# A change to a kernel

A Trainium2 kernel in Tile for eight cores. Each change is traced through the code before it is run; then its result is given, and at the end why.

## The inputs

From the reference program:

~~~python
kernel_name = 'mk_seq_postln_d1_jaxref_r4_0ffbc5'
_drawn_inputs = setup_float32
def setup_float32(seed: int=0):
    np.random.seed(seed)
    _w = jnp.asarray
    def _L0_attn_setup():
        import math
        import jax, jax.numpy as jnp
        import numpy as np
        NUM_HEAD = 16
        EMB = 512
        HEAD_DIM = EMB // NUM_HEAD
        B, T = (2, 512)
        def get_slopes(n):
            start = 2 ** (-2 ** (-(math.log2(n) - 3)))
            return np.array([start * start ** i for i in range(n)], dtype=np.float32)
        key = jax.random.key(0)
        ks = jax.random.split(key, 5)
        x = jax.random.normal(ks[0], (B, T, EMB), jnp.float32)
        def w(k, scale=0.02):
            return jax.random.normal(k, (EMB, EMB), jnp.float32) * scale
        return {'x': x, 'Wq': w(ks[1]), 'bq': jnp.zeros((EMB,), jnp.float32), 'Wk': w(ks[2]), 'bk': jnp.zeros((EMB,), jnp.float32), 'Wv': w(ks[3]), 'bv': jnp.zeros((EMB,), jnp.float32), 'Wo': w(ks[4], scale=0.02 / math.sqrt(24)), 'bo': jnp.zeros((EMB,), jnp.float32)}
    _L0_attn_in = _L0_attn_setup()
    def _L0_ffn_setup():
        import jax, jax.numpy as jnp
        import numpy as np
        D_MODEL = 512
        D_FF = 2048
        N_EXPERTS = 4
        B, S = (2, 512)
        key = jax.random.key(0)
        ks = jax.random.split(key, 6)
        scale = 0.02
        return {'hidden_states': jax.random.normal(ks[0], (B, S, D_MODEL), dtype=jnp.float32), 'Wr': jax.random.normal(ks[1], (D_MODEL, N_EXPERTS), dtype=jnp.float32) * scale, 'br': jnp.zeros((N_EXPERTS,), dtype=jnp.float32), 'Wg': jax.random.normal(ks[2], (N_EXPERTS, D_MODEL, D_FF), dtype=jnp.float32) * scale, 'Wu': jax.random.normal(ks[3], (N_EXPERTS, D_MODEL, D_FF), dtype=jnp.float32) * scale, 'Wd': jax.random.normal(ks[4], (N_EXPERTS, D_FF, D_MODEL), dtype=jnp.float32) * scale}
    _L0_ffn_in = _L0_ffn_setup()
    _d = {'L0_attn_x': _L0_attn_in['x'], 'L0_attn_Wq': _L0_attn_in['Wq'], 'L0_attn_bq': _L0_attn_in['bq'], 'L0_attn_Wk': _L0_attn_in['Wk'], 'L0_attn_bk': _L0_attn_in['bk'], 'L0_attn_Wv': _L0_attn_in['Wv'], 'L0_attn_bv': _L0_attn_in['bv'], 'L0_attn_Wo': _L0_attn_in['Wo'], 'L0_attn_bo': _L0_attn_in['bo'], 'L0_ffn_Wr': _L0_ffn_in['Wr'], 'L0_ffn_br': _L0_ffn_in['br'], 'L0_ffn_Wg': _L0_ffn_in['Wg'], 'L0_ffn_Wu': _L0_ffn_in['Wu'], 'L0_ffn_Wd': _L0_ffn_in['Wd']}
    _x0 = _d['L0_attn_x']
    _d['L0_attn_x'] = jax.random.normal(jax.random.fold_in(jax.random.key(0), 1), (4, 512, 512), dtype=_x0.dtype)
    del _x0
    return _d
def setup_float32(seed=0):
    import zlib
    import numpy as np
    out = dict(_drawn_inputs(seed))
    spreads = {'L0_attn_bq': (0.0, 0.8),
     'L0_attn_bk': (0.0, 0.8),
     'L0_attn_bv': (0.0, 0.8),
     'L0_attn_bo': (0.0, 0.1),
     'L0_ffn_br': (0.0, 0.394)}
    factors = {'L0_attn_Wq': 8.0, 'L0_attn_Wk': 8.0, 'L0_attn_Wv': 4.601, 'L0_attn_Wo': 3.733}
    for name, (base, spread) in spreads.items():
        noise = np.random.default_rng([zlib.crc32(name.encode()), seed]).standard_normal(out[name].shape)
        drawn = base * np.exp(spread * noise) if base else spread * noise
        out[name] = jnp.asarray(drawn.astype(out[name].dtype))
    for name, factor in factors.items():
        out[name] = (out[name] * factor).astype(out[name].dtype)
    return out
def setup_inputs():
    return {k: jnp.asarray(v).astype(jnp.bfloat16) for k, v in setup_float32(0).items()}
~~~

## The kernel

This version passes the check below.

~~~python
import math
import numpy as np
import ml_dtypes
import concourse.bass as bass
from concourse import mybir
from concourse.libnrt import (
    PhysicalAddress,
    get_dma_mask_from_physical,
    logical_to_physical_core_id,
)
from concourse.kernels.custom_comms.operand import DstId, remote_transfer
BF = mybir.dt.bfloat16
F32 = mybir.dt.float32
I32 = mybir.dt.int32
I16 = mybir.dt.int16
ALU = mybir.AluOpType
ACTF = mybir.ActivationFunctionType
AX = mybir.AxisListType
NEG = -1e30
FILL = (0, 0, 0, 0)
SLOPES = np.array([2.0 ** (-0.5 * (h + 1)) for h in range(16)], dtype=np.float32)
def input_shard_spec():
    return {
        "L0_attn_x": (("core_a", "core_b"), None, None),
        "L0_ffn_Wg": (None, None, "hbm"),
        "L0_ffn_Wu": (None, None, "hbm"),
        "L0_ffn_Wd": (None, "hbm", None),
    }
def _tile_of(c, t):
    return c if t == 0 else 3 - c
def _consts():
    base = np.zeros((2, 128, 768), np.float32)
    kaug = np.zeros((2, 128, 512), np.float32)
    p = np.arange(128)
    cm = np.zeros((2, 128, 256), np.float32)
    for c in range(2):
        order = [c, 1 - c, 3 - c, 2 + c]
        kpos = np.concatenate([t * 128 + p for t in order])
        for t, off, nk in ((0, 0, 256), (1, 256, 512)):
            q = _tile_of(c, t) * 128 + p
            k = kpos[:nk] if t == 0 else kpos.reshape(4, 128)[[0, 2, 1, 3]].reshape(-1)
            base[c, :, off : off + nk] = np.where(
                k[None, :] <= q[:, None], (k[None, :] - 256).astype(np.float32), NEG
            )
        ma = np.zeros(512)
        mb = np.zeros(512)
        if c == 0:
            ma[128:256] = NEG
        else:
            mb[384:512] = NEG
        for j in range(4):
            for r, v in enumerate((kpos - 256.0, np.ones(512), ma, mb)):
                kaug[c, 32 * j + r] = v
    tri = (p[:, None] < p[None, :]).astype(np.float32)
    e0 = np.zeros((128, 128))
    e0[0] = 1.0
    e01 = np.zeros((128, 128))
    e01[0:2] = 1.0
    offr = np.zeros((128, 8))
    offr[0] = np.tile([0.0, -512.0, 512.0, -1024.0], 2)
    offr[1] = np.tile([0.0, 1.0, 0.0, 1.0], 2)
    cst = np.concatenate([tri, np.ones((128, 128)), NEG * (p[:, None] > p[None, :]), e0, e01, offr], axis=1)
    fc = np.zeros((128, 64), np.float32)
    fc[:, 0:8] = np.tile([4.0, 3.0, 2.0, 1.0], 2)
    fc[:, 16:24] = np.tile([1.0, -1.0, 1.0, -1.0], 2)
    fc[:, 48] = -0.5
    for g in range(4):
        fc[:, 49 + g] = 1.0 / (math.sqrt(32.0) * SLOPES[4 * g + p // 32])
    fc[:, 24:32] = 128.0 * np.arange(8)[None, :] + p[:, None]
    iota = np.tile(np.arange(1024, dtype=np.int16)[None, :], (128, 1))
    b = ml_dtypes.bfloat16
    return base.astype(b), kaug.astype(b), cst.astype(b), fc, iota
def _phys(arm, r):
    return logical_to_physical_core_id(arm.logical - arm.logical % 8 + r, arm.node_id_4, trn_type="TRN2")
def _send(tcc, arm, jobs):
    transfers = []
    for r, mask, sem, src, dst in jobs:
        ph = _phys(arm, r)
        pa = PhysicalAddress.from_phys(ph)
        m = get_dma_mask_from_physical(arm.pa.phys, ph) & mask
        transfers.append(
            remote_transfer(
                dst_ids=[DstId(rid=pa.rid, pnc=pa.pnc)],
                dma_engine_mask=m,
                remote_sem=sem.sem,
                src=src,
                dst=dst,
            )
        )
    tcc.remote_dma_fused(transfers)
def kernel(tc, ins, outs):
    nc = tc.nc
    out = outs[0]
    x = ins["L0_attn_x"]
    Pool = mybir.EngineType.Pool
    ALL8 = [list(range(8))]
    d = {k.replace("L0_attn_", "").replace("L0_ffn_", ""): v for k, v in ins.items()}
    base_np, kaug_np, cst_np, fc_np, iota_np = _consts()
    base_d = nc.inline_tensor(base_np, name="c_base")
    kaug_d = nc.inline_tensor(kaug_np, name="c_kaug")
    ident_d = nc.inline_tensor(np.eye(128).astype(ml_dtypes.bfloat16), name="c_ident")
    cst_d = nc.inline_tensor(cst_np, name="c_cst")
    fc_d = nc.inline_tensor(fc_np, name="c_fc")
    iota_d = nc.inline_tensor(iota_np, name="c_iota")
    with tc.sbuf_pool(name="sb", bufs=1) as sb, tc.sbuf_pool(name="wk", bufs=2) as wk, tc.psum_pool(
        name="ps", bufs=1
    ) as ps, tc.manual_schedule(engines={mybir.EngineType.PE, mybir.EngineType.Activation, mybir.EngineType.DVE, mybir.EngineType.SP}):
        def S(shape, dt, name, tag=None):
            return sb.tile(shape, dt, name=name, tag=tag or name)
        rings = {}
        for tag, n in (("s", 2), ("t", 4), ("o", 2)):
            rings[tag] = [ps.tile([128, 512], F32, name=f"bank_{tag}{i}", tag=f"bank_{tag}{i}") for i in range(n)]
        def P(tag, dt=F32):
            bank = rings[tag].pop(0)
            rings[tag].append(bank)
            return bank if dt == F32 else bank[:].bitcast(BF)
        zt = S([128, 512], BF, "zt")
        nc.vector.memset(zt[:], 0.0)
        brow = S([128, 1032], BF, "brow")
        nc.vector.memset(brow[:], 0.0)
        def warm(n):
            for _ in range(n):
                bank = P("t")
                nc.tensor.matmul(bank[:], lhsT=zt[:, 0:128], rhs=zt[:], start=True, stop=True)
        for bank in rings["s"] + rings["o"] + rings["t"]:
            nc.tensor.matmul(bank[:], lhsT=zt[:, 0:128], rhs=zt[:], start=True, stop=True)
        ident_t = S([128, 128], BF, "ident")
        nc.scalar.dma_start(out=ident_t[:], in_=ident_d[:, :])
        ident = ident_t[:]
        wkk = S([128, 4, 512], BF, "wkk")
        nc.scalar.dma_start(out=wkk[:], in_=d["Wk"].rearrange("(k p) n -> p k n", p=128))
        wr = S([128, 4, 4], BF, "wr")
        pid_sp = nc.sync.partition_id()
        c = pid_sp % 2
        first_sp = pid_sp == 0
        xs = S([128, 2, 512], BF, "xs")
        for i, tl in enumerate((c, 3 - c)):
            nc.sync.dma_start(out=xs[:, i, :], in_=x[0, bass.ds(tl * 128, 128), :])
        bqk = S([128, 2, 4], BF, "bqk")
        nc.sync.dma_start(out=bqk[:, 1, :], in_=d["bk"].rearrange("(g p) -> p g", p=128))
        nc.sync.dma_start(out=bqk[:, 0, :], in_=d["bq"].rearrange("(g p) -> p g", p=128))
        fcs = S([128, 64], F32, "fcs")
        nc.scalar.dma_start(out=fcs[:], in_=fc_d[:, :])
        wq = S([128, 4, 512], BF, "wq")
        nc.sync.dma_start(out=wq[:], in_=d["Wq"].rearrange("(k p) n -> p k n", p=128))
        base = S([128, 768], BF, "base")
        nc.sync.dma_start(out=base[:], in_=base_d[bass.ds(c, 1), :, :].rearrange("o p n -> (o p) n"))
        wv = S([128, 4, 512], BF, "wv")
        nc.sync.dma_start(out=wv[:], in_=d["Wv"].rearrange("(k p) n -> p k n", p=128))
        cst = S([128, 648], BF, "cst")
        nc.sync.dma_start(out=cst[:], in_=cst_d[:, :])
        nc.gpsimd.dma_start(out=brow[0:1, 0:512], in_=d["bv"].rearrange("(o n) -> o n", o=1))
        qaugt = S([128, 4, 2, 128], BF, "qaugt")
        qaugm = [qaugt[:, g] for g in range(4)]
        kaug = S([128, 512], BF, "kaug")
        nc.sync.dma_start(out=kaug[:], in_=kaug_d[bass.ds(c, 1), :, :].rearrange("o p n -> (o p) n"))
        nc.gpsimd.dma_start(out=brow[0:1, 512:1024], in_=d["bo"].rearrange("(o n) -> o n", o=1))
        for i in range(2):
            nc.gpsimd.dma_start(
                out=brow[0:1, 1024 + 4 * i : 1028 + 4 * i], in_=d["br"].rearrange("(o n) -> o n", o=1)
            )
        nc.sync.dma_start(out=wr[:], in_=d["Wr"].rearrange("(k p) n -> p k n", p=128))
        KO = S([128, 4, 256], BF, "KO")
        KP = S([128, 4, 256], BF, "KP")
        XO = S([128, 2, 512], BF, "XO")
        gate = S([1, 64], BF, "gate")
        wo = S([128, 4, 512], BF, "wo")
        iota = S([128, 1024], I16, "iota")
        wg, wu, wd = [], [], []
        for e in range(4):
            wgu = S([128, 2, 4, 1024], BF, f"wgu{e}")
            wg.append(wgu[:, 0])
            wu.append(wgu[:, 1])
            wd.append(S([128, 8, 512], BF, f"wd{e}"))
        def load_gu(r, hf):
            for e in (2 * r, 2 * r + 1):
                for w, src in ((wg[e], d["Wg"]), (wu[e], d["Wu"])):
                    nc.sync.dma_start(
                        out=w[:, :, 512 * hf : 512 * hf + 512],
                        in_=src[e, :, 512 * hf : 512 * hf + 512].rearrange("(k p) n -> p k n", p=128),
                    )
        def load_d(r):
            for e in (2 * r, 2 * r + 1):
                nc.sync.dma_start(out=wd[e][:], in_=d["Wd"][e].rearrange("(f p) n -> p f n", p=128))
        def load_first():
            nc.sync.dma_start(out=gate[0:1, 0:32], in_=VP[0:1, 0, 0, 0:32])
            nc.sync.dma_start(out=wo[:], in_=d["Wo"].rearrange("(k p) n -> p k n", p=128))
            nc.sync.dma_start(out=iota[:], in_=iota_d[:, :])
            load_gu(0, 0)
            load_gu(1, 0)
            load_gu(0, 1)
        def load_second():
            nc.sync.dma_start(out=gate[0:1, 32:64], in_=XO[0:1, 0, 0:32])
            load_gu(1, 1)
            load_d(0)
            load_d(1)
        tri = cst[:, 0:128]
        ones = cst[:, 128:256]
        msk = cst[:, 256:384]
        e0 = cst[:, 384:512]
        e01 = cst[:, 512:640]
        offr = cst[:, 640:648]
        QTz = [S([128, 4, 256], BF, f"QTz{g}") for g in range(4)]
        for g in range(4):
            nc.vector.memset(QTz[g][:].rearrange("p j n -> p (j n)"), 0.0)
        nc.vector.memset(qaugt[:].rearrange("p g t n -> p (g t n)"), 0.0)
        nc.vector.memset(qaugt[:].rearrange("p g t (j n) -> p (g t j) n", n=32)[:, :, 0:1], 1.0)
        for t in range(2):
            nc.vector.memset(
                qaugt[:, :, t, :].rearrange("p g (j n) -> p g j n", n=32)[:, :, :, 2 + t : 3 + t], 1.0
            )
        bf32 = S([128, 2, 4], F32, "bf32")
        nc.vector.tensor_copy(out=bf32[:, 1, :], in_=bqk[:, 1, :])
        nc.vector.tensor_tensor(out=bf32[:, 0, :], in0=bqk[:, 0, :], in1=fcs[:, 49:53], op=ALU.mult)
        VO = S([128, 2, 16, 33], BF, "VO")
        VP = S([128, 2, 16, 33], BF, "VP")
        nc.vector.memset(VO[:, :, :, 32:33], 1.0)
        xT = S([128, 4, 256], BF, "xT")
        for half in range(2):
            pt = P("o", BF)
            for q in range(4):
                k, i = 2 * half + q // 2, q % 2
                nc.tensor.transpose(pt[:, 128 * q : 128 * q + 128], xs[:, i, 128 * k : 128 * k + 128], ident)
            dst = xT[:, 2 * half : 2 * half + 2, :].rearrange("p k n -> p (k n)")
            if half == 0:
                nc.scalar.copy(out=dst, in_=pt[:, 0:512])
            else:
                nc.vector.tensor_copy(out=dst, in_=pt[:, 0:512])
        QT = [S([128, 256], BF, f"QT{g}") for g in range(4)]
        def kblk(g, sl):
            return (KP if sl % 2 else KO)[:, g, 128 * (sl // 2) : 128 * (sl // 2) + 128]
        def vblk(sl, h):
            return (VP if sl % 2 else VO)[:, sl // 2, h, :]
        def kproj(g):
            pk = P("t")
            for k in range(4):
                nc.tensor.matmul(
                    pk[:, 0:256], lhsT=wkk[:, k, 128 * g : 128 * g + 128], rhs=xT[:, k, :], start=k == 0, stop=k == 3
                )
            if g % 2 == 0:
                nc.scalar.activation(
                    out=KO[:, g, :], in_=pk[:, 0:256], func=ACTF.Identity, bias=bf32[:, 1, g : g + 1], scale=1.0
                )
            else:
                nc.vector.tensor_scalar(
                    out=KO[:, g, :], in0=pk[:, 0:256], scalar1=bf32[:, 1, g : g + 1], scalar2=None, op0=ALU.add
                )
        def qproj(g):
            pq = P("t")
            for k in range(4):
                nc.tensor.matmul(
                    pq[:, 0:256], lhsT=wq[:, k, 128 * g : 128 * g + 128], rhs=xT[:, k, :], start=k == 0, stop=k == 3
                )
            qb = bf32[:, 0, g : g + 1]
            qs = fcs[:, 49 + g : 50 + g]
            if g == 0:
                nc.vector.tensor_scalar(
                    out=QT[g][:], in0=pq[:, 0:256], scalar1=qs, scalar2=qb, op0=ALU.mult, op1=ALU.add
                )
                for j in range(4):
                    r = slice(32 * j, 32 * j + 32)
                    if j < 2:
                        nc.scalar.activation(
                            out=QTz[g][r, j, :], in_=pq[r, 0:256], func=ACTF.Identity, bias=bf32[r, 0, g : g + 1],
                            scale=fcs[r, 49 + g : 50 + g],
                        )
                    else:
                        nc.vector.tensor_copy(out=QTz[g][r, j, :], in_=QT[g][r, :])
            else:
                nc.scalar.activation(out=QT[g][:], in_=pq[:, 0:256], func=ACTF.Identity, bias=qb, scale=qs)
                for j in range(4):
                    r = slice(32 * j, 32 * j + 32)
                    nc.gpsimd.tensor_copy(out=QTz[g][r, j, :], in_=QT[g][r, :])
        def vproj(i):
            pv = P("t")
            for k in range(4):
                nc.tensor.matmul(
                    pv[:], lhsT=xT[:, k, 128 * i : 128 * i + 128], rhs=wv[:, k, :], start=k == 0, stop=False
                )
            nc.tensor.matmul(pv[:], lhsT=e0, rhs=brow[:, 0:512], start=False, stop=True)
            nc.scalar.copy(out=VO[:, i, :, 0:32], in_=pv[:].rearrange("p (h e) -> p h e", e=32))
        def smax(g, j, t):
            n, o = ((256, 0), (512, 256))[t]
            r = slice(32 * j, 32 * j + 32)
            pa = P("s")
            q = slice(128 * t, 128 * t + 128)
            m = n // 2
            lh = QTz[g][:, j, q]
            if FILL[g] and t == 0:
                nc.tensor.matmul(
                    pa[:, 0 : FILL[g]], lhsT=zt[:, 0:128], rhs=zt[:, 0 : FILL[g]], start=True, stop=True
                )
            for n2, kk in enumerate((KO, KP)):
                rh = kk[:, g, 0:m]
                nc.tensor.matmul(pa[:, m * n2 : m * n2 + m], lhsT=lh, rhs=rh, start=n2 == 0, stop=n2 == 1)
            junk = wk.tile([128, 512], BF, name="junk", tag="junk", bufs=4)
            nc.vector.tensor_tensor_reduce(
                out=junk[:, 0:n], in0=pa[:, 0:n], in1=base[:, o : o + n], scale=-1.0,
                scalar=3e38, op0=ALU.add, op1=ALU.min, accum_out=qaugm[g][:, t, 32 * j + 1 : 32 * j + 2],
            )
        qa = [None] * 4
        def augT(g):
            pt = P("o", BF)
            for t in range(2):
                nc.tensor.transpose(pt[:, 128 * t : 128 * t + 128], qaugm[g][:, t, :], ident)
            qa[g] = S([128, 256], BF, f"qa{g}")
            if g == 3:
                nc.vector.tensor_copy(out=qa[g][:], in_=pt[:, 0:256])
            else:
                nc.scalar.copy(out=qa[g][:], in_=pt[:, 0:256])
        EX = {}
        def expo_qk(g, u, banks, which):
            w = 256 if u == 0 else 128
            qs = slice(256 - w, 256)
            for b2 in range(2):
                bl = 2 * u + b2
                kb = slice(128 * bl, 128 * bl + 128)
                pairs = {"q": (QT[g], kblk(g, bl)), "a": (qa[g], kaug[:, kb])}
                for n in which:
                    src, lh = pairs[n]
                    for j in range(4):
                        r = slice(32 * j, 32 * j + 32)
                        nc.tensor.matmul(
                            banks[j][:, w * b2 : w * b2 + w], lhsT=lh[r], rhs=src[r, qs],
                            start=(b2 == 0 and n == "q"), stop=False,
                        )
        def expo_end(g, u, banks):
            for j in range(4):
                nc.tensor.matmul(banks[j][:, 0:128], lhsT=ident, rhs=msk, start=False, stop=True)
            for j in range(4):
                n = 512 if u == 0 else 256
                e = wk.tile([128, n], BF, name=f"e{u}", tag=f"e{u}", bufs=8)
                nc.scalar.activation(out=e[:], in_=banks[j][:, 0:n], func=ACTF.Exp, scale=float(SLOPES[4 * g + j]))
                EX[g, u, j] = e
        def expo(g, u, banks=None):
            banks = banks or [P("t") for _ in range(4)]
            expo_qk(g, u, banks, "qa")
            expo_end(g, u, banks)
        OT = S([128, 4, 2, 128], BF, "OT")
        ON = {}
        def pv(g, ts=(0, 1), po=None):
            po = po or P("o")
            pov = po[:, 0:264].rearrange("p (t j e) -> p t j e", t=2, e=33)
            for j in range(4):
                h = 4 * g + j
                e0, e1 = EX[g, 0, j], EX[g, 1, j]
                parts = (
                    ((e0[:, 0:128], 0), (e0[:, 256:384], 1)),
                    ((e0[:, 128:256], 0), (e0[:, 384:512], 1), (e1[:, 0:128], 2), (e1[:, 128:256], 3)),
                )
                for t in ts:
                    for n, (lh, bl) in enumerate(parts[t]):
                        nc.tensor.matmul(
                            pov[:, t, j, :], lhsT=lh, rhs=vblk(bl, h), start=n == 0, stop=n == len(parts[t]) - 1
                        )
            w = slice(ts[0], ts[-1] + 1)
            n = len(ts)
            rec = wk.tile([128, 2, 4, 1], F32, name="rec", tag="rec")
            nc.vector.reciprocal(out=rec[:, w], in_=pov[:, w, :, 32:33])
            on = wk.tile([128, 2, 4, 32], BF, name="on", tag="on")
            nc.vector.tensor_tensor(
                out=on[:, w], in0=pov[:, w, :, 0:32], in1=rec[:, w].to_broadcast([128, n, 4, 32]), op=ALU.mult
            )
            for t in ts:
                ON[g, t] = on
        def pvB(g, ts=(0, 1), pt=None):
            pt = P("o", BF) if pt is None else pt[:].bitcast(BF)
            for t in ts:
                nc.tensor.transpose(
                    pt[:, 128 * t : 128 * t + 128], ON[g, t][:, t].rearrange("p j e -> p (j e)"), ident
                )
            a, b = 128 * ts[0], 128 * ts[-1] + 128
            dst = OT[:, g].rearrange("p t n -> p (t n)")[:, a:b]
            if g < 2:
                nc.scalar.copy(out=dst, in_=pt[:, a:b])
            else:
                nc.vector.tensor_copy(out=dst, in_=pt[:, a:b])
        def inter(g, **others):
            for i in range(8):
                smax(g, i // 2, i % 2)
                for f in others.get(f"u{i}", ()):
                    f()
        L = lambda f, *a: (lambda: f(*a))
        s_all, t_all, o_all = list(rings["s"]), list(rings["t"]), list(rings["o"])
        rings["s"] = s_all + [o_all[1]]
        rings["o"] = [o_all[0]]
        t5 = []
        with tc.collective(
            replica_groups=ALL8, shared_outs=[KP[:], VP[:]], sems=3, alternate_barrier_sems=True
        ) as cc:
            for h2 in range(2):
                kproj(2 * h2)
                kproj(2 * h2 + 1)
                hs = slice(2 * h2, 2 * h2 + 2)
                for arm in tc.SwitchCoreId([Pool], n=512):
                    rank = arm.logical % 8
                    _send(cc, arm, [(rank ^ 1, 0xFFFF, cc.sems[h2], KO[:, hs], KP[:, hs])])
            cc.wait_inc(cc.sems[0], 16, acquire=[KP[:, 0:2]])
            cc.wait_inc(cc.sems[1], 16, acquire=[KP[:, 2:4]])
            qproj(0)
            def send_v():
                for arm in tc.SwitchCoreId([Pool], n=512):
                    rank = arm.logical % 8
                    _send(cc, arm, [(rank ^ 1, 0xFFFF, cc.sems[2], VO[:], VP[:])])
                cc.wait_inc(cc.sems[2], 16, acquire=[VP[:]])
            inter(0, u1=[L(qproj, 1)], u3=[L(vproj, 0)], u5=[L(qproj, 2)])
            inter(
                1, u0=[L(vproj, 1), send_v], u2=[L(augT, 0), lambda: rings["t"].extend(t5)],
                u3=[L(expo, 0, 0)], u5=[L(qproj, 3)],
            )
        load_first()
        for g in (2, 3):
            inter(
                g, u1=[L(expo, g - 2, 1)], u2=[L(augT, g - 1)], u4=[L(expo, g - 1, 0)], u5=[L(pv, g - 2)],
                u7=[L(pvB, g - 2)],
            )
        expo(2, 1)
        augT(3)
        rings["s"], rings["t"], rings["o"] = s_all, t_all, o_all
        s0, s1 = s_all
        o0, o1 = o_all
        t0, t1, t2, t3 = t_all
        b30 = [s0, s1, o1, t0]
        expo_qk(3, 0, b30, "q")
        expo_qk(3, 0, b30, "a")
        expo_end(3, 0, b30)
        expo(3, 1, [t1, t2, t3, o0])
        pv(2, po=s0)
        pw = {0: s1, 1: o1}
        def wo_start(t):
            nc.tensor.matmul(pw[t][:], lhsT=e0, rhs=brow[:, 512:1024], start=True, stop=False)
            nc.tensor.matmul(pw[t][:], lhsT=ident, rhs=xs[:, t, :], start=False, stop=False)
        def wo_mm(t, *gs):
            for g in gs:
                nc.tensor.matmul(pw[t][:], lhsT=OT[:, g, t, :], rhs=wo[:, g, :], start=False, stop=g == 3)
        wo_start(0)
        wo_mm(0, 0)
        wo_start(1)
        pvB(2, pt=t0)
        pv(3, (0,), po=s0)
        wo_mm(0, 1)
        wo_mm(1, 0)
        pv(3, (1,), po=t1)
        pvB(3, (0,), pt=t2)
        wo_mm(0, 2)
        wo_mm(1, 1)
        wo_mm(0, 3)
        pvB(3, (1,), pt=t3)
        wo_mm(1, 2)
        wo_mm(1, 3)
        def lst(r):
            st = wk.tile([128, 6], F32, name="st", tag="st")
            nc.vector.bn_stats(out=st[:], in_=r)
            return st
        def lrs(st):
            mv = wk.tile([128, 2], F32, name="mv", tag="mv")
            rs = wk.tile([128, 2], F32, name="rs", tag="rs")
            nc.vector.bn_aggr(out=mv[:], in_=st[:])
            nc.vector.tensor_scalar(out=rs[:, 1:2], in0=mv[:, 1:2], scalar1=1e-5, scalar2=None, op0=ALU.add)
            nc.gpsimd.tensor_tensor(out=rs[:, 0:1], in0=rs[:, 1:2], in1=fcs[:, 48:49], op=ALU.pow)
            return mv, rs
        def lapply(dst, r, mv, rs):
            nc.vector.tensor_scalar(
                out=dst, in0=r, scalar1=mv[:, 0:1], scalar2=rs[:, 0:1], op0=ALU.subtract, op1=ALU.mult
            )
        def lapply_act(dst, r, mv, rs):
            nb = wk.tile([128, 1], F32, name="nb", tag="nb")
            nc.vector.scalar_tensor_tensor(
                out=nb[:], in0=mv[:, 0:1], scalar=-1.0, in1=rs[:, 0:1], op0=ALU.mult, op1=ALU.mult
            )
            nc.scalar.activation(out=dst, in_=r, func=ACTF.Identity, bias=nb[:], scale=rs[:, 0:1])
        first_act = nc.scalar.partition_id() == 0
        x1 = S([128, 2, 512], BF, "x1")
        stA = lst(pw[0][:])
        mrA = lrs(stA)
        stB = lst(pw[1][:])
        warm(5)
        mx = S([128, 4, 1], F32, "mx")
        nmx = S([128, 2, 1], F32, "nmx")
        sc = S([128, 4, 4], F32, "sc")
        sm = S([128, 4, 1], F32, "sm")
        oh = S([128, 4, 4], F32, "oh")
        ohs = S([128, 4, 4], BF, "ohs")
        pj = S([128, 4, 4], F32, "pj")
        ps_ = S([128, 4, 1], F32, "ps_")
        ex = S([128, 2, 4], F32, "ex")
        tw = S([128, 2, 1], F32, "tw")
        cnt = S([1, 4], I32, "cnt")
        Pm = [S([128, 4, 512], BF, f"Pm{r}") for r in range(2)]
        XT = S([128, 4, 4, 128], BF, "XT", "wq")
        XPs = [x1[:, 0, :], x1[:, 1, :], XO[:, 0, :], XO[:, 1, :]]
        pl = P("o")
        pr = P("o")
        def ra(i, act):
            pt = P("t", BF)
            for k in range(4):
                nc.tensor.transpose(pt[:, 128 * k : 128 * k + 128], XPs[i][:, 128 * k : 128 * k + 128], ident)
            dst = XT[:, i].rearrange("p k n -> p (k n)")
            if act:
                nc.scalar.copy(out=dst, in_=pt[:, 0:512])
            else:
                nc.vector.tensor_copy(out=dst, in_=pt[:, 0:512])
        def rl(i):
            o = pl[:, 4 * i : 4 * i + 4]
            nc.tensor.matmul(o, lhsT=e0, rhs=brow[:, 1024:1028], start=True, stop=False)
            for k in range(4):
                nc.tensor.matmul(o, lhsT=XT[:, i, k, :], rhs=wr[:, k, :], start=False, stop=k == 3)
        def rb(*ii):
            plv = pl[:, 0:16].rearrange("p (i e) -> p i e", e=4)
            w = slice(ii[0], ii[-1] + 1)
            n = len(ii)
            nc.vector.tensor_reduce(out=mx[:, w], in_=plv[:, w], axis=AX.X, op=ALU.max)
            for i in ii:
                nc.vector.scalar_tensor_tensor(
                    out=sc[:, i, :], in0=plv[:, i, :], scalar=mx[:, i], in1=fcs[:, 0:4], op0=ALU.is_equal, op1=ALU.mult
                )
            nc.vector.tensor_reduce(out=sm[:, w], in_=sc[:, w], axis=AX.X, op=ALU.max)
            nc.vector.tensor_tensor(
                out=ohs[:, w], in0=sc[:, w], in1=sm[:, w].to_broadcast([128, n, 4]), op=ALU.is_equal
            )
            for i in ii:
                nc.vector.scalar_tensor_tensor(
                    out=oh[:, i, :], in0=sc[:, i, :], scalar=sm[:, i], in1=fcs[:, 16:20], op0=ALU.is_equal, op1=ALU.mult
                )
            for i in ii:
                if i < 2:
                    nc.vector.tensor_scalar(out=nmx[:, i], in0=mx[:, i], scalar1=-1.0, scalar2=None, op0=ALU.mult)
        def rc(i):
            o = pr[:, 4 * i : 4 * i + 4]
            nc.tensor.matmul(o, lhsT=e01, rhs=offr[:, 0:4], start=True, stop=False)
            for i2 in range(i):
                nc.tensor.matmul(o, lhsT=ones, rhs=ohs[:, i2, :], start=False, stop=False)
            nc.tensor.matmul(o, lhsT=tri, rhs=ohs[:, i, :], start=False, stop=True)
        def rd(i):
            nc.vector.tensor_tensor_reduce(
                out=pj[:, i, :], in0=pr[:, 4 * i : 4 * i + 4], in1=oh[:, i, :], scale=1.0, scalar=0.0,
                op0=ALU.mult, op1=ALU.add, accum_out=ps_[:, i],
            )
        def rp(i, r):
            nc.vector.tensor_scalar(
                out=Pm[r][:, i, :], in0=iota[:, 512 * r : 512 * r + 512], scalar1=ps_[:, i], scalar2=None,
                op0=ALU.is_equal,
            )
        with tc.collective(replica_groups=ALL8, shared_outs=[XO[:]], sems=2, alternate_barrier_sems=True) as cc:
            def send_x1(t):
                for arm in tc.SwitchCoreId([Pool], n=512):
                    rank = arm.logical % 8
                    _send(cc, arm, [(rank ^ 1, 0xFFFF, cc.sems[t], x1[:, t], XO[:, t])])
            lapply_act(x1[:, 0, :], pw[0][:], *mrA)
            send_x1(0)
            mrB = lrs(stB)
            lapply(x1[:, 1, :], pw[1][:], *mrB)
            send_x1(1)
            for t in range(2):
                cc.wait_inc(cc.sems[t], 16, acquire=[XO[:, t]])
        ra(0, True)
        ra(1, False)
        warm(1)
        ra(2, True)
        rl(0)
        rl(1)
        rb(0, 1)
        ra(3, True)
        warm(1)
        rl(2)
        rc(0)
        rc(1)
        rl(3)
        load_second()
        rb(2, 3)
        for i in range(2):
            nc.scalar.activation(
                out=ex[:, i, :], in_=pl[:, 4 * i : 4 * i + 4], func=ACTF.Exp, bias=nmx[:, i], accum_out=tw[:, i]
            )
        dum = S([128, 1], F32, "dum")
        nc.scalar.activation(out=dum[:], in_=fcs[:, 48:49], func=ACTF.Silu)
        warm(3)
        pc = P("t")
        for i in range(4):
            nc.tensor.matmul(pc[:, 0:4], lhsT=ones, rhs=ohs[:, i, :], start=i == 0, stop=i == 3)
        rc(2)
        rc(3)
        nc.vector.tensor_scalar(out=cnt[:], in0=pc[0:1, 0:4], scalar1=1.0, scalar2=None, op0=ALU.max)
        for i in range(4):
            rd(i)
        for i in range(4):
            rp(i, 0)
        nb4 = S([128, 8], F32, "nb4")
        nc.vector.tensor_copy(out=nb4[:, 0:4], in_=pc[:, 0:4])
        for i in range(4):
            rp(i, 1)
        sh = S([1, 1], I32, "sh")
        pos2 = S([128, 4, 1], F32, "pos2")
        psh = S([128, 4, 1], BF, "psh")
        psl = S([128, 4, 1], BF, "psl")
        mab = S([128, 2, 4], F32, "mab")
        nc.vector.tensor_tensor(out=nb4[:, 4:5], in0=nb4[:, 0:1], in1=nb4[:, 3:4], op=ALU.add)
        nc.vector.tensor_scalar(out=nb4[:, 7:8], in0=nb4[:, 1:2], scalar1=-1.0, scalar2=512.0, op0=ALU.mult, op1=ALU.add)
        nc.vector.tensor_scalar(out=mab[:, 0, :], in0=fcs[:, 24:28], scalar1=nb4[:, 0:1], scalar2=None, op0=ALU.is_ge)
        nc.vector.tensor_scalar(out=nb4[:, 5:6], in0=nb4[:, 4:5], scalar1=-512.0, scalar2=None, op0=ALU.add)
        nc.vector.tensor_scalar(out=nb4[:, 6:7], in0=nb4[:, 4:5], scalar1=-1024.0, scalar2=None, op0=ALU.add)
        nc.vector.tensor_copy(out=sh[:], in_=nb4[0:1, 4:5])
        nc.vector.scalar_tensor_tensor(
            out=mab[:, 1, :], in0=fcs[:, 24:28], scalar=nb4[:, 7:8], in1=mab[:, 0, :], op0=ALU.is_lt, op1=ALU.mult
        )
        nc.vector.scalar_tensor_tensor(
            out=pos2[:], in0=ohs[:, :, 2:3], scalar=nb4[:, 5:6], in1=ps_[:], op0=ALU.mult, op1=ALU.add
        )
        nc.vector.tensor_scalar(out=mab[:, 0, :], in0=mab[:, 1, :], scalar1=-1.0, scalar2=1.0, op0=ALU.mult, op1=ALU.add)
        nc.vector.scalar_tensor_tensor(
            out=pos2[:], in0=ohs[:, :, 3:4], scalar=nb4[:, 6:7], in1=pos2[:], op0=ALU.mult, op1=ALU.add
        )
        nc.vector.reciprocal(out=tw[:], in_=tw[:])
        nc.vector.tensor_copy(out=psh[:], in_=pos2[:])
        nc.vector.tensor_tensor(out=psl[:], in0=pos2[:], in1=psh[:], op=ALU.subtract)
        warm(3)
        srs = {}
        def load_counts(*es):
            ns = [
                nc.values_load(
                    cnt[0:1, e : e + 1], engines=(mybir.EngineType.PE,), min_val=1, max_val=512,
                    skip_runtime_bounds_check_because="a count of at most 512 tokens, clamped to at least 1",
                )
                for e in es
            ]
            for e in es:
                srs[e] = nc.tensor.shape_register(e)
            nc.tensor.move_shape(
                [srs[e] for e in es], [[(1 if e % 2 == 0 else -1, n)] for e, n in zip(es, ns)]
            )
        def view(ap, e):
            v = ap[:, 0:512] if e % 2 == 0 else ap[:, 511::-1]
            return v.shape_from_register(srs[e])
        PTt = [S([128, 2, 512], BF, f"PT{b}", f"QTz{b}") for b in range(2)]
        PT = [PTt[b // 2][:, b % 2, :] for b in range(4)]
        Xs = [[S([128, 512], BF, f"Xs{r}{k}", None) for k in range(4)] for r in range(2)]
        Y = [[None] * 4, [None] * 4]
        H = [[None] * 8, [None] * 8]
        def permute(r):
            for k in range(4):
                px = P("s" if k < 2 else "o")
                for e in (2 * r, 2 * r + 1):
                    for i in range(4):
                        nc.tensor.matmul(
                            view(px, e),
                            lhsT=XPs[i][:, 128 * k : 128 * k + 128],
                            rhs=view(Pm[r][:, i, :], e),
                            start=i == 0,
                            stop=i == 3,
                        )
                if k % 2 == 0:
                    nc.scalar.copy(out=Xs[r][k][:], in_=px[:])
                else:
                    nc.vector.tensor_copy(out=Xs[r][k][:], in_=px[:])
        posr = S([128, 512], I16, "posr")
        def pos_rows():
            pz = P("o")
            for i in range(4):
                for n, part in enumerate((psh, psl)):
                    nc.tensor.matmul(
                        pz[:, 128 * i : 128 * i + 128], lhsT=part[:, i].to_broadcast([128, 128]), rhs=ident,
                        start=n == 0, stop=n == 1,
                    )
            nc.vector.tensor_copy(out=posr[:], in_=pz[:])
        def ptrans(n):
            nc.vector.tensor_scalar(
                out=PT[n], in0=posr[:], scalar1=fcs[:, 24 + n : 25 + n], scalar2=None, op0=ALU.is_equal
            )
        def gu(r, f):
            pg = P("s")
            pu = P("t")
            for e in (2 * r, 2 * r + 1):
                for pp, w in ((pg, wg[e]), (pu, wu[e])):
                    for k in range(4):
                        nc.tensor.matmul(
                            view(pp, e), lhsT=w[:, k, 128 * f : 128 * f + 128], rhs=view(Xs[r][k], e),
                            start=k == 0, stop=k == 3,
                        )
            sg = wk.tile([128, 512], BF, name="sg", tag="sg")
            nc.scalar.activation(out=sg[:], in_=pg[:], func=ACTF.Silu)
            H[r][f] = wk.tile([128, 512], BF, name="H", tag=f"e{1 - r}", bufs=8)
            nc.vector.tensor_tensor(out=H[r][f][:], in0=pu[:], in1=sg[:], op=ALU.mult)
        Y0t = [S([128, 2, 512], BF, f"Y0{h2}") for h2 in range(2)]
        Y0 = [Y0t[q // 2][:, q % 2, :] for q in range(4)]
        Y1 = [S([128, 1536], BF, f"Y1{q}", ("wgu1", "wgu2", "wgu3", "wq")[q]) for q in range(4)]
        def down(r, q):
            py = P("o")
            for e in (2 * r, 2 * r + 1):
                for f in range(8):
                    nc.tensor.matmul(
                        view(py, e), lhsT=wd[e][:, f, 128 * q : 128 * q + 128], rhs=view(H[r][f], e),
                        start=f == 0, stop=f == 7,
                    )
            dsts = [Y0[q]] if r == 0 else [Y1[q][:, bass.ds(shift + 512 * n, 512)] for n in range(2)]
            for dst in dsts:
                if q % 2 == 0:
                    nc.scalar.copy(out=dst, in_=py[:])
                else:
                    nc.vector.tensor_copy(out=dst, in_=py[:])
            return py
        def ytr(pt, src, b, qs):
            for q in qs:
                nc.tensor.transpose(pt[:, 128 * q : 128 * q + 128], src[q][:, b : b + 128], ident)
        load_counts(0, 1)
        permute(0)
        load_counts(2, 3)
        permute(1)
        pos_rows()
        for f2 in range(0, 8, 2):
            for r in range(2):
                for f in (f2, f2 + 1):
                    gu(r, f)
                    ptrans(f // 2) if r and f % 2 else None
        shift = nc.values_load(
            sh[0:1, 0:1], engines=(mybir.EngineType.Activation, mybir.EngineType.DVE), min_val=0, max_val=512,
            skip_runtime_bounds_check_because="a sum of two counts of at most 512 tokens together",
        )
        Z = S([128, 2, 4, 2, 512], BF, "Z", "wgu0")
        nc.gpsimd.memset(Z[:].rearrange("p a b i n -> p (a b i n)").bitcast(F32), 0.0)
        for r, q in ((0, 0), (1, 0), (1, 1), (0, 1), (1, 2), (1, 3), (0, 2)):
            down(r, q)
        YS = S([128, 4, 512], BF, "YS", "Pm0")
        YB = S([128, 4, 512], BF, "YB", "Pm1")
        for b in range(4):
            pt = P("t", BF)
            ytr(pt, Y1, 512 + 128 * b, range(4))
            nc.scalar.activation(out=YB[:, b, :], in_=pt[:, 0:512], func=ACTF.Copy, scale=mab[:, 1, b : b + 1])
        pyl = down(0, 3)
        pa = [s0, s1, o0 if pyl is o1 else o1, pyl]
        pab = [bank[:].bitcast(BF) for bank in pa]
        for b in range(3):
            ytr(pab[b], Y0, 128 * b, range(3))
        for b in range(4):
            ytr(pab[b], Y0, 128 * b, (3,) if b < 3 else range(4))
            nc.vector.scalar_tensor_tensor(
                out=YS[:, b, :], in0=pab[b][:, 0:512], scalar=mab[:, 0, b : b + 1], in1=YB[:, b, :],
                op0=ALU.mult, op1=ALU.add,
            )
        up = {i: P("t") for i in (2, 0, 3, 1)}
        ysend = S([128, 2, 512], BF, "ysend", "xs")
        R = S([128, 2, 512], BF, "R", "wv")
        u0 = S([128, 2, 512], F32, "u0", "wkk")
        fin = S([128, 2, 512], BF, "fin")
        def unperm(*ii):
            for b in range(4):
                for i in ii:
                    nc.tensor.matmul(
                        up[i][:], lhsT=PT[b][:, 128 * i : 128 * i + 128], rhs=YS[:, b, :],
                        start=b == 0, stop=(b == 3 and i != 1),
                    )
            for i in ii:
                if i >= 2:
                    nc.scalar.copy(out=ysend[:, i - 2, :], in_=up[i][:])
        def own(i):
            nc.vector.scalar_tensor_tensor(
                out=u0[:, i, :], in0=up[i][:], scalar=tw[:, i], in1=x1[:, i, :], op0=ALU.mult, op1=ALU.add
            )
        with tc.collective(replica_groups=ALL8, shared_outs=[R[:]], sems=2, alternate_barrier_sems=True) as cc:
            for t in range(2):
                unperm(*((2, 0), (3,))[t])
                for arm in tc.SwitchCoreId([Pool], n=512):
                    rank = arm.logical % 8
                    _send(cc, arm, [(rank ^ 1, 0xFFFF, cc.sems[t], ysend[:, t], R[:, t])])
                if t == 0:
                    own(0)
            unperm(1)
            for t in range(2):
                cc.wait_inc(cc.sems[t], 16, acquire=[R[:, t]])
        with tc.collective(replica_groups=ALL8, shared_outs=[Z[:]], sems=8, alternate_barrier_sems=True) as cc:
            rt = [wk.tile([128, 512], F32, name=f"r{t}", tag=f"r{t}", bufs=1) for t in range(2)]
            def resid(t):
                if t == 1:
                    nc.tensor.matmul(up[1][:], lhsT=ident, rhs=R[:, 1], start=False, stop=True)
                    nc.vector.scalar_tensor_tensor(
                        out=rt[1][:], in0=up[1][:], scalar=tw[:, 1], in1=x1[:, 1, :], op0=ALU.mult, op1=ALU.add
                    )
                    return
                nc.vector.scalar_tensor_tensor(
                    out=rt[t][:], in0=R[:, t, :], scalar=tw[:, t], in1=u0[:, t, :], op0=ALU.mult, op1=ALU.add
                )
            def send_z(t):
                for arm in tc.SwitchCoreId([Pool], n=512):
                    rank = arm.logical % 8
                    b, c_ = rank // 2, rank % 2
                    dst = Z[:, t, b, c_ if t == 0 else 1 - c_, :]
                    _send(cc, arm, [(0, 0xFFFF, cc.sems[4 * t + b], fin[:, t], dst)])
            def wait_z(t):
                for arm in tc.SwitchCoreId([Pool], n=512):
                    if arm.logical % 8 == 0:
                        for b in range(4):
                            cc.wait_inc(cc.sems[4 * t + b], 32 if b < 2 else 16, acquire=[Z[:, t, b]])
            def outs_z(t):
                for b in range(4):
                    eng, first = ((nc.sync, first_sp), (nc.scalar, first_act))[b % 2]
                    eng.dma_start(
                        out=out[b, 256 * t : 256 * t + 256, :].rearrange("(i p) n -> p i n", p=128),
                        in_=Z[:, t, b],
                        cond=first,
                    )
            resid(0)
            m0 = lrs(lst(rt[0][:]))
            lapply(fin[:, 0, :], rt[0][:], *m0)
            send_z(0)
            resid(1)
            m1 = lrs(lst(rt[1][:]))
            lapply(fin[:, 1, :], rt[1][:], *m1)
            wait_z(0)
            outs_z(0)
            send_z(1)
            wait_z(1)
        outs_z(1)
~~~

## The check

Each version is built for the chip and then run in the instruction-level simulator with its race detector on. The run must end, and the outputs must be finite and agree with the reference within bounds. A version can fail by a data race, a semaphore race, a deadlock, NaN or inf, wrong values, a read of memory that it has not written, or a refusal by the build. The simulator fills memory that was never written with NaN and refuses most reads of bytes that still belong to an earlier tile. Tile gives a tile its slot at its first write; tiles of one tag take their slots in the order in which the code first writes them, while other ready work may be reordered; a deadlock over slots is found when the kernel is built.

## Change 1, to the kernel above

~~~diff
--- before.py
+++ after.py
@@ -593,20 +593,15 @@
         pos2 = S([128, 4, 1], F32, "pos2")
         psh = S([128, 4, 1], BF, "psh")
         psl = S([128, 4, 1], BF, "psl")
-        mab = S([128, 2, 4], F32, "mab")
+        mgap = S([128, 2, 512], BF, "mgap", "wkk")
         nc.vector.tensor_tensor(out=nb4[:, 4:5], in0=nb4[:, 0:1], in1=nb4[:, 3:4], op=ALU.add)
         nc.vector.tensor_scalar(out=nb4[:, 7:8], in0=nb4[:, 1:2], scalar1=-1.0, scalar2=512.0, op0=ALU.mult, op1=ALU.add)
-        nc.vector.tensor_scalar(out=mab[:, 0, :], in0=fcs[:, 24:28], scalar1=nb4[:, 0:1], scalar2=None, op0=ALU.is_ge)
         nc.vector.tensor_scalar(out=nb4[:, 5:6], in0=nb4[:, 4:5], scalar1=-512.0, scalar2=None, op0=ALU.add)
         nc.vector.tensor_scalar(out=nb4[:, 6:7], in0=nb4[:, 4:5], scalar1=-1024.0, scalar2=None, op0=ALU.add)
         nc.vector.tensor_copy(out=sh[:], in_=nb4[0:1, 4:5])
         nc.vector.scalar_tensor_tensor(
-            out=mab[:, 1, :], in0=fcs[:, 24:28], scalar=nb4[:, 7:8], in1=mab[:, 0, :], op0=ALU.is_lt, op1=ALU.mult
-        )
-        nc.vector.scalar_tensor_tensor(
             out=pos2[:], in0=ohs[:, :, 2:3], scalar=nb4[:, 5:6], in1=ps_[:], op0=ALU.mult, op1=ALU.add
         )
-        nc.vector.tensor_scalar(out=mab[:, 0, :], in0=mab[:, 1, :], scalar1=-1.0, scalar2=1.0, op0=ALU.mult, op1=ALU.add)
         nc.vector.scalar_tensor_tensor(
             out=pos2[:], in0=ohs[:, :, 3:4], scalar=nb4[:, 6:7], in1=pos2[:], op0=ALU.mult, op1=ALU.add
         )
@@ -682,9 +677,9 @@
             nc.vector.tensor_tensor(out=H[r][f][:], in0=pu[:], in1=sg[:], op=ALU.mult)
         Y0t = [S([128, 2, 512], BF, f"Y0{h2}") for h2 in range(2)]
         Y0 = [Y0t[q // 2][:, q % 2, :] for q in range(4)]
-        Y1 = [S([128, 1536], BF, f"Y1{q}", ("wgu1", "wgu2", "wgu3", "wq")[q]) for q in range(4)]
-        def down(r, q):
-            py = P("o")
+        Y1 = [S([128, 1536], BF, f"Y1{q}", ("wgu1", "wd1", "wgu3", "wq")[q]) for q in range(4)]
+        Y1m = [S([128, 512], BF, f"Y1m{q}", f"Xs1{q}") for q in range(4)]
+        def down(r, q, py):
             for e in (2 * r, 2 * r + 1):
                 for f in range(8):
                     nc.tensor.matmul(
@@ -693,53 +688,68 @@
                     )
             dsts = [Y0[q]] if r == 0 else [Y1[q][:, bass.ds(shift + 512 * n, 512)] for n in range(2)]
             for dst in dsts:
-                if q % 2 == 0:
+                if r == 0:
+                    nc.vector.tensor_tensor(out=dst, in0=py[:], in1=mgap[:, 0, :], op=ALU.mult)
+                else:
                     nc.scalar.copy(out=dst, in_=py[:])
-                else:
-                    nc.vector.tensor_copy(out=dst, in_=py[:])
-            return py
-        def ytr(pt, src, b, qs):
+            if r:
+                nc.vector.tensor_tensor(out=Y1m[q][:], in0=Y1[q][:, 512:1024], in1=mgap[:, 1, :], op=ALU.mult)
+        def gap_masks():
+            nc.vector.tensor_scalar(
+                out=mgap[:, 0, :], in0=iota[:, 0:512], scalar1=nb4[:, 0:1], scalar2=None, op0=ALU.is_ge
+            )
+            nc.vector.scalar_tensor_tensor(
+                out=mgap[:, 1, :], in0=iota[:, 0:512], scalar=nb4[:, 7:8], in1=mgap[:, 0, :],
+                op0=ALU.is_lt, op1=ALU.mult,
+            )
+            nc.vector.tensor_scalar(
+                out=mgap[:, 0, :], in0=mgap[:, 1, :], scalar1=-1.0, scalar2=1.0, op0=ALU.mult, op1=ALU.add
+            )
+        def ytr(pt, src, b, qs, first, last):
             for q in qs:
-                nc.tensor.transpose(pt[:, 128 * q : 128 * q + 128], src[q][:, b : b + 128], ident)
+                nc.tensor.matmul(
+                    pt[:, 128 * q : 128 * q + 128], lhsT=src[q][:, 128 * b : 128 * b + 128], rhs=ident,
+                    start=first and q == 0, stop=last and q == 3,
+                )
         load_counts(0, 1)
         permute(0)
         load_counts(2, 3)
         permute(1)
-        pos_rows()
         for f2 in range(0, 8, 2):
             for r in range(2):
                 for f in (f2, f2 + 1):
                     gu(r, f)
-                    ptrans(f // 2) if r and f % 2 else None
+                    if r and f % 2:
+                        if f == 1:
+                            pos_rows()
+                            gap_masks()
+                        ptrans(f // 2)
         shift = nc.values_load(
             sh[0:1, 0:1], engines=(mybir.EngineType.Activation, mybir.EngineType.DVE), min_val=0, max_val=512,
             skip_runtime_bounds_check_because="a sum of two counts of at most 512 tokens together",
         )
         Z = S([128, 2, 4, 2, 512], BF, "Z", "wgu0")
         nc.gpsimd.memset(Z[:].rearrange("p a b i n -> p (a b i n)").bitcast(F32), 0.0)
-        for r, q in ((0, 0), (1, 0), (1, 1), (0, 1), (1, 2), (1, 3), (0, 2)):
-            down(r, q)
+        banks = [o0, o1, t0, t1]
+        for n, (r, q) in enumerate(((0, 0), (1, 0), (1, 1), (1, 2), (1, 3), (0, 1), (0, 2))):
+            down(r, q, banks[n % 4])
         YS = S([128, 4, 512], BF, "YS", "Pm0")
-        YB = S([128, 4, 512], BF, "YB", "Pm1")
+        pa = [s0, s1, t2, t3]
         for b in range(4):
-            pt = P("t", BF)
-            ytr(pt, Y1, 512 + 128 * b, range(4))
-            nc.scalar.activation(out=YB[:, b, :], in_=pt[:, 0:512], func=ACTF.Copy, scale=mab[:, 1, b : b + 1])
-        pyl = down(0, 3)
-        pa = [s0, s1, o0 if pyl is o1 else o1, pyl]
-        pab = [bank[:].bitcast(BF) for bank in pa]
-        for b in range(3):
-            ytr(pab[b], Y0, 128 * b, range(3))
+            ytr(pa[b], Y1m, b, range(4), True, False)
+        down(0, 3, t1)
         for b in range(4):
-            ytr(pab[b], Y0, 128 * b, (3,) if b < 3 else range(4))
-            nc.vector.scalar_tensor_tensor(
-                out=YS[:, b, :], in0=pab[b][:, 0:512], scalar=mab[:, 0, b : b + 1], in1=YB[:, b, :],
-                op0=ALU.mult, op1=ALU.add,
-            )
-        up = {i: P("t") for i in (2, 0, 3, 1)}
+            ytr(pa[b], Y0, b, range(3), False, False)
+        for b in range(4):
+            ytr(pa[b], Y0, b, (3,), False, True)
+            if b % 2 == 0:
+                nc.scalar.copy(out=YS[:, b, :], in_=pa[b][:])
+            else:
+                nc.vector.tensor_copy(out=YS[:, b, :], in_=pa[b][:])
+        up = {2: o0, 0: o1, 3: t0, 1: t1}
         ysend = S([128, 2, 512], BF, "ysend", "xs")
         R = S([128, 2, 512], BF, "R", "wv")
-        u0 = S([128, 2, 512], F32, "u0", "wkk")
+        u0 = S([128, 2, 512], F32, "u0", "wgu2")
         fin = S([128, 2, 512], BF, "fin")
         def unperm(*ii):
             for b in range(4):
~~~

### Trace

1. The diff, in order.
 - `mab` ([128,2,4] F32) and its three writes go. `mgap` ([128,2,512] BF) appears under tag `wkk`.
 - `Y1[1]` moves from tag `wgu2` to tag `wd1`. `Y1m[q]` ([128,512] BF) is new under tags `Xs10`..`Xs13`. `down` takes its bank as an argument.
 - `down` evacuates r=0 by a DVE multiply with `mgap[:,0]`, and r=1 by two ACT copies into `Y1[q]`, then a DVE multiply into `Y1m[q]`.
 - `gap_masks()` writes `mgap`; `ytr` becomes an fp32 accumulating matmul against `ident`.
 - `pos_rows()` moves inside the `gu` loop, with `gap_masks()` after it.
 - The down order becomes (0,0),(1,0),(1,1),(1,2),(1,3),(0,1),(0,2) over banks o0,o1,t0,t1. `YB` goes; `pa` is s0,s1,t2,t3; `down(0,3,t1)` follows the `Y1m` part of `ytr`.
 - `up` gets fixed banks; `u0` moves from tag `wkk` to tag `wgu2`.

2. `mgap` on tag `wkk`. The earlier tile is `wkk`, last read by `kproj(3)` in the first collective. `mgap` is first written in `gap_masks()`, after `gu(1,1)`. Its readers after `gap_masks()` are the `down` calls. `u0` has left this tag, so no third tile waits there. Sizes: `mgap` is 2048 bytes, `wkk` 4096. Closed.

3. Values of the masks. `iota[:,0:512]` holds 0..511, as I16. `nb4[:,0:1]` is count 0 and `nb4[:,7:8]` is 512 minus count 1; both are written by DVE before `gap_masks()`. `mgap[:,1]` is 1 for columns n0 <= p < 512-n1, and `mgap[:,0]` becomes its complement. The old `mab` used `fcs[:,24:28]`, which is 128b+p per partition, so the same token positions now run along the free axis. `Y0` and `Y1` are laid out before the transpose with positions on the free axis, so the masks fit. Closed.

4. Coverage of `Y1[q]`. For n=0 the copy covers shift..shift+511, for n=1 shift+512..shift+1023. With shift from 0 to 512, the read at 512..1023 is always inside the written range. The registers for `shift` are loaded for ACT and DVE; only ACT now uses them, which is legal. Closed.

5. `ytr` as matmul. `lhsT=src[q][:,128b:128b+128]`, `rhs=ident`, all BF, output 128 fp32 columns at 128q, four of them making one 2 KiB bank. The Trainium skill on PSUM says that a matmul with `first_mm` clears the written bits of the bank, and that one without it overwrites where the bit is clear. `start` is true only for the `Y1m` part with q=0. Regions q=1..3 then find clear bits and overwrite; the `Y0` part finds set bits and adds. No second `start` hits s0, s1, t2 or t3 before `YS` is read. Closed.

6. Operands of `down`. The DVE multiply takes `py` in PSUM and `mgap` in SBUF, so it has one PSUM tensor input. The product goes to BF in SBUF. The `Y1m` multiply has two SBUF inputs, both starting at partition 0. Legal.

7. `Y1m` on tags `Xs1{q}`. `S(..., f"Xs{r}{k}", None)` gives tag = name, so the tag exists. `Xs[1][k]` is last read by `gu(1,7)`, which precedes every `down` on PE. Both are 1024 bytes. Closed.

8. `Y1[1]` on tag `wd1`. The earlier tile of this tag is `wd[1]`, from `wd.append(S([128, 8, 512], BF, f"wd{e}"))`, with `bufs=1` in pool `sb`. Who reads `wd[1]`, and when is the last read? In `down(r, q, py)` the loop is `for e in (2 * r, 2 * r + 1)` with `lhsT=wd[e][:, f, ...]`. For r=0, e is 0 and 1. So `wd[1]` is read by `down(0,0)`, `down(0,1)`, `down(0,2)` and `down(0,3)`. The last is issued after the list loop and after four `ytr` calls.

9. When is `Y1[1]` first written? In the third call of the list, `down(1,1)`, by `nc.scalar.copy(out=dst, in_=py[:])` on ACT. The slot of `wd1` can be given only when every access to `wd[1]` has finished, `down(0,3)` included. So that ACT copy waits for PE matmuls of `down(0,3)`.

10. Can PE reach `down(0,3)` without that copy? PE and ACT are both in `manual_schedule`. Trips with banks `banks[n % 4]`:
 - n=0: (0,0) on o0; n=1: (1,0) on o1; n=2: (1,1) on t0; n=3: (1,2) on t1.
 - n=4: (1,3) on o0, which needs the DVE multiply of (0,0); that one is free to run.
 - n=5: (0,1) on o1, which needs ACT's two copies of (1,0). `Y1[0]` sits on `wgu1`, whose readers ended with `gu(0,7)`, so they run.
 - n=6: (0,2) on t0, which needs ACT's copies of (1,1) to have read t0. The first of those copies waits for the slot of `wd1`.
 PE therefore stops before the matmuls of `down(0,2)`, which themselves read `wd[1]`. `down(0,3)` lies behind them.

11. Could any reordering break the cycle? Even if PE work were moved freely, `down(0,2)` writes bank t0 after `down(1,1)`, so it must follow the blocked copy by the dependency on t0 itself. The read of `wd[1]` in `down(0,2)` must precede the release that the copy needs. The cycle copy(1,1) -> release of `wd[1]` -> `down(0,2)` -> t0 free -> copy(1,1) stands on data and slots alone. A second cycle runs through `ytr` of `Y1m[1]`, which PE issues before `down(0,3)` and which needs `Y1[1]`.

12. Was this also present before? Tag `wgu2` held `wgu2`, read only by `gu(1,f)`, all issued before the first `down`. That slot was free at the first write, so the move to `wd1` creates the cycle.

13. `Y1[0]`, `Y1[2]` and `Y1[3]`: tags `wgu1`, `wgu3` and `wq`. The last two hold weights read by `gu` and `XT` read by `rl`, all finished earlier. Their sizes fit: 3072 bytes against 16384 for a `wgu` tile and 4096 for the `wq` slot. Closed.

14. `u0` on tag `wgu2`: last read of `wgu2` is `gu(1,7)`; `u0` is 4096 bytes. Closed. `Z` stays on `wgu0`.

15. `pos_rows()` after `gu(1,1)`: it uses `P("o")` and writes `posr`, and `ptrans(0)` comes after it in the same branch. `psh` and `psl` are written earlier on DVE. Closed.

16. `up` banks: o0 last held (1,3), o1 (0,1), t0 (0,2), t1 (0,3). Each is evacuated before `unperm` by a tracked read. `unperm` covers i=2 and 0, then 3, then 1, each with its own bank. Closed.

17. Weighing. Masks, accumulation, new operands and bank reuse hold. The one fault is the slot of `wd1`: `Y1[1]` claims it while three of four `down(0,q)` calls still have to read `wd[1]`, and PE cannot reach them without the blocked copy. This is certain on every schedule and is met before any value could be compared. The forecast is a deadlock over slots, found when the kernel is built.

Verdict before the run: it deadlocks (chance of passing: 3 in 100).

### Result

The version deadlocked.

~~~text
concourse.bass_interp.DeadlockException: Deadlock detected!
Tile Y11_3551 (needed by I-4046, InstTensorCopy from kernel.py::694) is waiting for a slot of tag 'wd1' of pool 'sb' (bufs=1); all of that tag's slots are held by wd1_165.
If the tiles on a line above must be live at the same time, raise bufs= for their tag or give some of them another tag.
Core 0, ins I-4047, InstTensorCopy from kernel.py::694 deadlocked waiting for instruction I-4046, InstTensorCopy from kernel.py::694 to complete in instruction I-4047
Core 0, ins I-4048, InstTensorTensor from kernel.py::696 deadlocked waiting for instruction I-4047, InstTensorCopy from kernel.py::694 to complete in instruction I-4048
Core 0, ins I-4048, InstTensorTensor from kernel.py::696 deadlocked waiting for instruction I-4046, InstTensorCopy from kernel.py::694 to complete in instruction I-4048
Core 0, ins I-4065, InstTensorCopy from kernel.py::694 deadlocked waiting for instruction I-4047, InstTensorCopy from kernel.py::694 to start in instruction I-4065
Core 0, ins I-4067, InstTensorTensor from kernel.py::696 deadlocked waiting for instruction I-4048, InstTensorTensor from kernel.py::696 to start in instruction I-4067
Core 0, ins I-4085, InstTensorCopy from kernels/tile_own_c86285dbe3
~~~

## Trying a fix

Steps 8 to 11 hold this fault: tile `Y11_3551` needs tag `wd1` while `wd1_165` holds its only slot, and I-4046, the first copy at line 694, waits. `Y1[1]` must take a slot whose readers finish before `down`; `wgu2` was its earlier one.

~~~diff
--- before.py
+++ after.py
@@ -678,5 +678,5 @@
         Y0t = [S([128, 2, 512], BF, f"Y0{h2}") for h2 in range(2)]
         Y0 = [Y0t[q // 2][:, q % 2, :] for q in range(4)]
-        Y1 = [S([128, 1536], BF, f"Y1{q}", ("wgu1", "wd1", "wgu3", "wq")[q]) for q in range(4)]
+        Y1 = [S([128, 1536], BF, f"Y1{q}", ("wgu1", "wgu2", "wgu3", "wq")[q]) for q in range(4)]
         Y1m = [S([128, 512], BF, f"Y1m{q}", f"Xs1{q}") for q in range(4)]
         def down(r, q, py):
~~~

The last read of `wgu2` is in `gu(1, 7)`, ahead of every `down`, so the slot comes free without any blocked copy. The new risk is a third tile on that tag: `u0` follows `Y1[1]`, whose last reader is the multiply into `Y1m[1]`, earlier on DVE than `own(0)`. Both fit in 16384 bytes. The mask arithmetic, the fp32 accumulation in `ytr` and the fixed banks have not been run to the end, and are the remaining doubt. Chance of passing: 88 in 100.

The patched version passed the check.

The run confirms the cause and the forecast: the patched version passed, though it was not run on a chip. One changed tag cures the fault. It gives up only the move of `Y1[1]` to `wd1`; the masks, `Y1m`, the accumulation in `ytr` and the fixed banks stay. `u0` now follows `Y1[1]` on `wgu2`, and its first write comes later on DVE than the multiply that reads `Y1[1]` last.

## Why change 1 failed

The deciding rule is in the message: one slot, still held; the order of the readers comes from the code. Before the change `Y1[1]` was protected because its tag `wgu2` held a tile read only by `gu(1, f)`, issued ahead of every `down`.

The build stops while the instructions are being ordered, so no program exists and nothing reaches a chip.

The trace in hindsight. The forecast was right, by the real cause. Steps 8 to 10 decided it, and step 11's second path, through `ytr` of `Y1m[1]`, also stands; the patched version has neither. One sentence of step 17 is false: it says that PE cannot reach any of the three remaining `down(0,q)` calls without the blocked copy. By step 10 itself, `down(0,1)` at n=5 waits only for the copies of (1,0), which run; only (0,2) and (0,3) are out of reach. The forecast does not depend on this. The pass of the patched version settles, for the simulator, the doubts closed in steps 2 to 7 and 13 to 16: masks, accumulation into four banks, `Y1m` tags, fixed banks, and `u0` on `wgu2`, there with `Y1[1]` ahead of it.

To carry over. When a tile is moved to another tag with one slot, list every access, read or write, to the tile that holds the slot and check that none of them waits, for instance through its engine's order, another slot, a PSUM bank or data, for the new tile's first write. A reader that comes later in the code than that write is the one to suspect; it deadlocks only if it waits for the write.
